# A change to a kernel

A Trainium2 kernel in raw Bass. Each change is traced through the code before it is run; then its result is given, and at the end why.

## The inputs

From the reference program:

~~~python
kernel_name = 'mk_dlrm_tower_d1_rec_r8_9862b5'
~~~

The reference program's inputs, by name, type and shape:

~~~text
dense_ctx: float32 [2048, 16]
ids: int32 [2048, 27]
tbl_0: float32 [125000, 128]
tbl_1: float32 [12500, 128]
tbl_2: float32 [12500, 128]
tbl_3: float32 [1250, 128]
tbl_4: float32 [1000, 128]
tbl_5: float32 [1000, 128]
tbl_6: float32 [12500, 128]
tbl_7: float32 [1000, 128]
tbl_8: float32 [12500, 128]
tbl_9: float32 [12500, 128]
tbl_10: float32 [1250, 128]
tbl_11: float32 [1000, 128]
tbl_12: float32 [1250, 128]
tbl_13: float32 [1000, 128]
tbl_14: float32 [1250, 128]
tbl_15: float32 [12500, 128]
tbl_16: float32 [1000, 128]
tbl_17: float32 [12500, 128]
tbl_18: float32 [1000, 128]
tbl_19: float32 [1250, 128]
tbl_20: float32 [1250, 128]
tbl_21: float32 [1000, 128]
tbl_22: float32 [1000, 128]
tbl_23: float32 [1000, 128]
tbl_24: float32 [1250, 128]
tbl_25: float32 [1000, 128]
tbl_26: float32 [1000, 128]
W_top1: float32 [367, 512]
b_top1: float32 [512]
W_top2: float32 [512, 256]
b_top2: float32 [256]
W_top3: float32 [256, 1]
~~~

## The kernel

This version passes the check below.

~~~python
import concourse.bass as bass
from concourse import mybir
from contextlib import ExitStack
BATCH = 2048
FEATURES = 27
TABLE_ROWS = [125000, 12500, 12500, 1250, 1000, 1000, 12500, 1000, 12500, 12500, 1250, 1000, 1250, 1000, 1250, 12500,
              1000, 12500, 1000, 1250, 1250, 1000, 1000, 1000, 1250, 1000, 1000]
DIM = 128
DENSE = 16
HIDDEN1 = 512
HIDDEN2 = 256
P = 128
N_LOOKUP = 10
LOOKUP_ROWS = min(TABLE_ROWS)
LOOKUP = [f for f in range(FEATURES) if TABLE_ROWS[f] == LOOKUP_ROWS][:N_LOOKUP]
GATHER = [f for f in range(FEATURES) if f not in LOOKUP]
PART_ROWS = 8
LOOKUP_PARTS = LOOKUP_ROWS // PART_ROWS
EVEN_PARTS = LOOKUP_PARTS // 16 * 16
TABLE_LOADS = 2 * 16
ORDER = GATHER + LOOKUP
CHUNK = 256
N_CHUNKS = BATCH // CHUNK
GROUP = 4
LANE = CHUNK // GROUP
HALVES = CHUNK // P
COLS = GROUP * FEATURES
HALF_LANE = LANE // HALVES
DIST = (FEATURES - 1) // 2
N_TILES = (9, 9, 8)
K_TILES = len(N_TILES)
PAIR_ROWS = N_TILES[0] * DIST
DENSE_ROWS = (P - PAIR_ROWS, DENSE - (P - PAIR_ROWS), 0)
K_ROWS = tuple(PAIR_ROWS + d for d in DENSE_ROWS)
SLOT_SIZES = (4, 4, 3, 3, 3)
SLOTS = [list(range(sum(SLOT_SIZES[:g]), sum(SLOT_SIZES[:g + 1]))) for g in range(len(SLOT_SIZES))]
N_GATHERS = HALVES * len(SLOTS)
T_PER_BANK = 4
N_GRAMS = LANE // T_PER_BANK
HALF_GRAMS = N_GRAMS // HALVES
GRAMS_EACH = N_GRAMS // 2
UNIT_ROWS = 2
UNITS_PER_TABLE = PART_ROWS // UNIT_ROWS
N_UNITS = N_LOOKUP * UNITS_PER_TABLE
UNIT_RING = 4
ID_PARTS = 5
TABLES_PER_PART = N_LOOKUP // ID_PARTS
UNITS_PER_PART = N_UNITS // ID_PARTS
LOOKUP_BANKS = 2
GATHER_BANKS = 2
STAGES = 4
TABLES_AHEAD = 2
LAYERS = ("layer1", "layer2", "layer3")
EARLY_UNITS = 12
SPLIT_AT = 0.5
LAYERS_AT = (0.66, 0.80, 0.92)
GRAMS_FROM, GRAMS_TO = 0.12, 0.56
def merged(*timed):
    return [event for at, event in sorted((pair for events in timed for pair in events), key=lambda pair: pair[0])]
def spread(events, first=0.0, end=1.0, offset=0.5):
    return [(first + (end - first) * (n + offset) / len(events), event) for n, event in enumerate(events)]
def grams_of(c, h):
    return [("gram", c, h * HALF_GRAMS + b) for b in range(HALF_GRAMS)]
def gathers_of(c, h):
    return [("gather", c, h * len(SLOTS) + g) for g in range(len(SLOTS))]
def first_order():
    return merged(spread([("unit", 0, u) for u in range(N_UNITS)]), spread(gathers_of(0, 0), 0.05, 0.75))
def half_order(c, h):
    if h == 0:
        return merged(spread([("unit", c, u) for u in range(EARLY_UNITS, N_UNITS)]), spread(gathers_of(c, 0), offset=0.6),
                      spread(grams_of(c - 1, 1), GRAMS_FROM, GRAMS_TO))
    events = [spread([("unit", c + 1, u) for u in range(EARLY_UNITS)]), spread(gathers_of(c, 1), offset=0.6),
              spread(grams_of(c, 0), GRAMS_FROM, GRAMS_TO)]
    if c > 0:
        events.append([(SPLIT_AT, ("split", c - 1, None))])
        events.append(list(zip(LAYERS_AT, [(layer, c - 1, None) for layer in LAYERS])))
    return merged(*events)
def last_order():
    c = N_CHUNKS - 1
    order = half_order(c, 0)
    order += merged(spread(gathers_of(c, 1), offset=0.9), spread(grams_of(c, 0), 0.0, 0.5))
    order.append(("split", c - 1, None))
    order += grams_of(c, 1)
    order += [(layer, c - 1, None) for layer in LAYERS]
    return order + [(part, c, None) for part in ("split",) + LAYERS]
def dlrm_tower(nc, dense_t, ids, lookup_ids, tables, w1, b1, w2, b2, w3, y_out):
    fp32, fp32r, i32 = mybir.dt.float32, mybir.dt.float32r, mybir.dt.int32
    ALU, ACT = mybir.AluOpType, mybir.ActivationFunctionType
    o1_tiles, o2_tiles = HIDDEN1 // P, HIDDEN2 // P
    LAYER_BANKS = 2
    TILES_PER_BANK = o1_tiles // LAYER_BANKS
    with ExitStack() as ctx:
        def sbuf(name, shape, dt=fp32):
            return ctx.enter_context(nc.sbuf_tensor(name, shape, dt))
        def psum(name):
            return ctx.enter_context(nc.psum_tensor(name, [P, 512], fp32))
        def semaphore(name):
            return ctx.enter_context(nc.semaphore(name))
        x_dram = nc.dram_tensor("gram_dram", [2, FEATURES, FEATURES, GROUP, LANE], fp32, kind="Internal").ap()
        identity = sbuf("identity", [P, P])
        index = [sbuf(f"index{p}", [P, HALVES, FEATURES], i32) for p in range(2)]
        rows = [sbuf(f"rows{g}", [P, len(SLOTS[g]) * DIM]) for g in range(len(SLOTS))]
        table_hi = sbuf("table_hi", [LOOKUP_PARTS, N_LOOKUP, PART_ROWS, DIM], fp32r)
        table_lo = sbuf("table_lo", [LOOKUP_PARTS, N_LOOKUP, PART_ROWS, DIM], fp32r)
        row_number_int = sbuf("row_number_int", [P, PART_ROWS], i32)
        row_number = sbuf("row_number", [P, PART_ROWS])
        ids_all = [sbuf(f"ids_all{part}", [P, TABLES_PER_PART, CHUNK], i32) for part in range(ID_PARTS)]
        one_hot = [sbuf(f"one_hot{i}", [LOOKUP_PARTS, UNIT_ROWS, CHUNK], fp32r) for i in range(UNIT_RING)]
        emb = [sbuf(f"emb{p}", [P, LANE, FEATURES, GROUP]) for p in range(2)]
        gram = sbuf("gram", [COLS, FEATURES, GROUP, HALF_LANE])
        z = sbuf("z", [P, K_TILES, CHUNK])
        z_hi = sbuf("z_hi", [P, K_TILES, CHUNK], fp32r)
        z_lo = sbuf("z_lo", [P, K_TILES, CHUNK], fp32r)
        w1_hi = sbuf("w1_hi", [P, K_TILES, HIDDEN1], fp32r)
        w1_lo = sbuf("w1_lo", [P, K_TILES, HIDDEN1], fp32r)
        STAGE_COLS = STAGES * PART_ROWS * DIM
        w1_flat = emb[1][:, :, :, :].rearrange("p t f s -> p (t f s)")[:, STAGE_COLS:STAGE_COLS + K_TILES * HIDDEN1]
        w1_sb = w1_flat.rearrange("p (k o) -> p k o", k=K_TILES)
        w2_sb = sbuf("w2_sb", [P, o1_tiles, HIDDEN2])
        w3_sb = sbuf("w3_sb", [P, o2_tiles])
        b1_sb = sbuf("b1_sb", [P, o1_tiles])
        b2_sb = sbuf("b2_sb", [P, o2_tiles])
        h1 = sbuf("h1", [P, o1_tiles, CHUNK])
        h2 = sbuf("h2", [P, o2_tiles, CHUNK])
        y_sb = sbuf("y_sb", [1, CHUNK])
        gather_ps = [psum(f"gather_ps{i}") for i in range(GATHER_BANKS)]
        lookup_ps = [psum(f"lookup_ps{i}")[:, 0:CHUNK] for i in range(LOOKUP_BANKS)]
        gram_ps = [psum(f"gram_ps{i}") for i in range(2)]
        layer_ps = [psum(f"layer_ps{i}") for i in range(LAYER_BANKS)]
        w1_in = semaphore("w1_in")
        weights_in = semaphore("weights_in")
        ident_zero = semaphore("ident_zero")
        consts_ready = semaphore("consts_ready")
        row_number_ready = semaphore("row_number_ready")
        stage_in = [semaphore(f"stage_in{i}") for i in range(STAGES)]
        table_hi_ready = semaphore("table_hi_ready")
        table_lo_ready = semaphore("table_lo_ready")
        index_ready = [semaphore(f"index_ready{p}") for p in range(2)]
        rows_in = [semaphore(f"rows_in{g}") for g in range(len(SLOTS))]
        transposed = semaphore("transposed")
        gather_out = semaphore("gather_out")
        ids_ready = [semaphore(f"ids_ready{part}") for part in range(ID_PARTS)]
        unit_ready = semaphore("unit_ready")
        unit_free = semaphore("unit_free")
        lookup_out = semaphore("lookup_out")
        gram_full = semaphore("gram_full")
        gram_out_act = semaphore("gram_out_act")
        gram_out_dve = semaphore("gram_out_dve")
        x_written = semaphore("x_written")
        z_ready = semaphore("z_ready")
        z_cleared = semaphore("z_cleared")
        z_hi_ready = semaphore("z_hi_ready")
        z_split = semaphore("z_split")
        w1_hi_ready = semaphore("w1_hi_ready")
        w1_split = semaphore("w1_split")
        l1_full = semaphore("l1_full")
        h1_ready = semaphore("h1_ready")
        l2_full = semaphore("l2_full")
        h2_ready = semaphore("h2_ready")
        l3_full = semaphore("l3_full")
        y_ready = semaphore("y_ready")
        y_stored = semaphore("y_stored")
        sp_passed = semaphore("sp_passed")
        pool_passed = semaphore("pool_passed")
        act_passed = semaphore("act_passed")
        ROWS_FREE = len(SLOTS)
        GATHER_FREE = GATHER_BANKS
        LOOKUP_FREE = LOOKUP_BANKS
        GRAM_FREE = 1
        DMA_FREE = 16
        SPLIT_FREE = 1
        W1_EVEN = PAIR_ROWS // 16 * 16 - 16
        W1_LOADS = 2 * 16 * K_TILES
        WEIGHT_LOADS = 16 * 4
        X_WRITES = 16 * GROUP
        Z_READS = 16 * (K_TILES + 3)
        def settle(engine):
            passed = {nc.sync: sp_passed, nc.gpsimd: pool_passed, nc.scalar: act_passed}
            engine.sem_inc(passed[engine], 1)
        def copy_grams(copy, b, done):
            src = gram_ps[b % 2][0:COLS, 0:T_PER_BANK * COLS].rearrange("m (t n s) -> m n s t", s=GROUP, n=FEATURES)
            t = b % HALF_GRAMS * T_PER_BANK
            copy(gram[:, :, :, t:t + T_PER_BANK], src).then_inc(done, 1)
        def stage(i):
            flat = emb[1][:, :, :, :].rearrange("p t f s -> p (t f s)")
            return flat[0:LOOKUP_PARTS, i * PART_ROWS * DIM:(i + 1) * PART_ROWS * DIM]
        loop_order = [event for c in (1, 2) for h in range(HALVES) for event in half_order(c, h)]
        block = ctx.enter_context(nc.Block())
        @block.sync
        def _(sp):
            sp.sem_inc(x_written, DMA_FREE)
            sp.sem_inc(z_ready, DMA_FREE)
            def load_index(c, p):
                src = ids[bass.ds(c * CHUNK, CHUNK), :].rearrange("(h p) f -> p h f", p=P)
                sp.dma_start(index[p][:, :, :], src).then_inc(index_ready[p], 16)
            def load_ids(c, part):
                src = lookup_ids[part * TABLES_PER_PART:(part + 1) * TABLES_PER_PART, bass.ds(c * CHUNK, CHUNK)]
                sp.dma_start(ids_all[part][:, :, :], src.partition_broadcast(P)).then_inc(ids_ready[part], 16)
            def load_table(k):
                src = tables[LOOKUP[k]].rearrange("(p r) d -> p (r d)", r=PART_ROWS)
                for part in (slice(0, EVEN_PARTS), slice(EVEN_PARTS, LOOKUP_PARTS)):
                    sp.dma_start(stage(k % STAGES)[part, :], src[part, :]).then_inc(stage_in[k % STAGES], 16)
            def prefetch_ids(c, part):
                sp.wait_ge(unit_ready, (c - 1) * N_UNITS + (part + 1) * UNITS_PER_PART)
                settle(sp)
                load_ids(c, part)
            def prefetch_index(c, p):
                sp.wait_ge(transposed, (c - 1) * N_GATHERS + ROWS_FREE)
                settle(sp)
                load_index(c, p)
            def load_dense(c):
                sp.wait_ge(z_split, c + SPLIT_FREE)
                settle(sp)
                sp.dma_start(z[PAIR_ROWS:K_ROWS[0], 0, :],
                             dense_t[0:DENSE_ROWS[0], bass.ds(c * CHUNK, CHUNK)]).then_inc(z_ready, 16)
                sp.dma_start(z[PAIR_ROWS:K_ROWS[1], 1, :],
                             dense_t[DENSE_ROWS[0]:DENSE, bass.ds(c * CHUNK, CHUNK)]).then_inc(z_ready, 16)
            def store_grams(c, p, h):
                sp.wait_ge(gram_out_act, c * GRAMS_EACH + (h + 1) * GRAMS_EACH // HALVES + GRAM_FREE)
                sp.wait_ge(gram_out_dve, c * GRAMS_EACH + (h + 1) * GRAMS_EACH // HALVES + GRAM_FREE)
                settle(sp)
                t_half = slice(h * HALF_LANE, (h + 1) * HALF_LANE)
                for s in range(GROUP):
                    sp.dma_start(x_dram[p, :, :, s, t_half], gram[s:COLS:GROUP, :, s, :]).then_inc(x_written, 16)
            def load_pairs(c, p):
                sp.wait_ge(x_written, (c + 1) * HALVES * X_WRITES + DMA_FREE)
                settle(sp)
                diagonal, base = (FEATURES + 1) * CHUNK, p * FEATURES * FEATURES * CHUNK
                for k in range(K_TILES):
                    src = bass.AP(x_dram.tensor, base + sum(N_TILES[:k]) * diagonal + CHUNK,
                                  [[diagonal, N_TILES[k]], [CHUNK, DIST], [1, CHUNK]])
                    sp.dma_start(z[0:N_TILES[k] * DIST, k, :], src).then_inc(z_ready, 16)
                src = bass.AP(x_dram.tensor, base + (DIST + 1) * CHUNK, [[diagonal, DIST], [1, CHUNK]])
                sp.dma_start(z[N_TILES[2] * DIST:PAIR_ROWS, 2, :], src).then_inc(z_ready, 16)
            load_index(0, 0)
            load_table(0)
            load_ids(0, 0)
            load_table(1)
            k0 = 0
            for k in range(K_TILES):
                for part in (slice(0, W1_EVEN), slice(W1_EVEN, K_ROWS[k])):
                    sp.dma_start(w1_sb[part, k, :], w1[k0 + part.start:k0 + part.stop, :]).then_inc(w1_in, 16)
                k0 += K_ROWS[k]
            for k in range(2, STAGES):
                load_table(k)
                load_ids(0, k - 1)
            load_index(1, 1)
            for k in range(STAGES, N_LOOKUP):
                sp.wait_ge(table_hi_ready, k - STAGES + 1)
                sp.wait_ge(table_lo_ready, k - STAGES + 1)
                load_table(k)
                if k - 1 < ID_PARTS:
                    load_ids(0, k - 1)
            for part in range(ID_PARTS):
                prefetch_ids(1, part)
            sp.dma_start(w2_sb[:, :, :], w2.rearrange("(k p) o -> p k o", p=P)).then_inc(weights_in, 16)
            sp.dma_start(w3_sb[:, :], w3).then_inc(weights_in, 16)
            sp.dma_start(b1_sb[:, :], b1).then_inc(weights_in, 16)
            sp.dma_start(b2_sb[:, :], b2).then_inc(weights_in, 16)
            store_grams(0, 0, 0)
            sp.wait_ge(z_cleared, 1)
            def step(c, p):
                prefetch_index(c + 1, 1 - p)
                for part in range(ID_PARTS // 2):
                    prefetch_ids(c + 1, part)
                store_grams(c - 1, 1 - p, 1)
                load_dense(c - 1)
                load_pairs(c - 1, 1 - p)
                for part in range(ID_PARTS // 2, ID_PARTS):
                    prefetch_ids(c + 1, part)
                sp.wait_ge(z_ready, (c - 1) * Z_READS + DMA_FREE)
                store_grams(c, p, 0)
            with sp.Fori(0, N_CHUNKS // 2 - 1) as i:
                step(i * 2 + 1, 1)
                step(i * 2 + 2, 0)
            last = N_CHUNKS - 1
            store_grams(last - 1, 0, 1)
            load_dense(last - 1)
            load_pairs(last - 1, 0)
            sp.wait_ge(z_ready, (last - 1) * Z_READS + DMA_FREE)
            for h in range(HALVES):
                store_grams(last, 1, h)
            load_dense(last)
            load_pairs(last, 1)
            sp.wait_ge(y_stored, 16 * N_CHUNKS + DMA_FREE)
        @block.gpsimd
        def _(pool):
            def gathers(c, p, use):
                pool.wait_ge(index_ready[p], (use + 1) * 16)
                settle(pool)
                for k in range(N_GATHERS):
                    h, g = divmod(k, len(SLOTS))
                    pool.wait_ge(transposed, c * N_GATHERS + k + 1)
                    settle(pool)
                    for j, n in enumerate(SLOTS[g]):
                        f = ORDER[n]
                        pool.indirect_dma_start(
                            rows[g][:, j * DIM:(j + 1) * DIM], None, tables[f],
                            bass.IndirectOffsetOnAxis(index[p][:, h, f:f + 1], 0)).then_inc(rows_in[g], 16)
            nc.gpsimd.iota(row_number_int[:, :], [[1, PART_ROWS]], base=0, channel_multiplier=PART_ROWS
                           ).then_inc(consts_ready, 1)
            nc.gpsimd.memset(identity[:, :], 0.0).then_inc(ident_zero, 1)
            pool.wait_ge(ident_zero, 1)
            nc.gpsimd.affine_select(out=identity[:, :], in_=identity[:, :], compare_op=ALU.not_equal, fill=1.0,
                                    base=0, pattern=[[-1, P]], channel_multiplier=1).then_inc(consts_ready, 1)
            with pool.Fori(0, N_CHUNKS // 2) as i:
                gathers(i * 2, 0, i)
                gathers(i * 2 + 1, 1, i)
        @block.tensor
        def _(pe):
            pe.sem_inc(transposed, ROWS_FREE)
            pe.sem_inc(unit_free, UNIT_RING)
            pe.sem_inc(l1_full, LAYER_BANKS)
            def gather(c, k):
                g = k % len(SLOTS)
                pe.wait_ge(rows_in[g], (c * HALVES + k // len(SLOTS) + 1) * 16 * len(SLOTS[g]))
                pe.wait_ge(gather_out, c * N_GATHERS + k + 1)
                for j in range(len(SLOTS[g])):
                    last = nc.tensor.transpose(gather_ps[k % GATHER_BANKS][:, j * P:(j + 1) * P],
                                               rows[g][:, j * DIM:(j + 1) * DIM], identity[:, :])
                last.then_inc(transposed, 1)
            def lookup_unit(c, u):
                k, part = divmod(u, UNITS_PER_TABLE)
                if part == 0:
                    pe.wait_ge(lookup_out, c * N_LOOKUP + k + 1)
                pe.wait_ge(unit_ready, c * N_UNITS + u + 1)
                for r in range(UNIT_ROWS):
                    row = part * UNIT_ROWS + r
                    for table in (table_hi, table_lo):
                        last = nc.tensor.matmul(lookup_ps[k % LOOKUP_BANKS], table[:, k, row, :],
                                                one_hot[u % UNIT_RING][:, r, :],
                                                start=(row == 0 and table is table_hi),
                                                stop=(row == PART_ROWS - 1 and table is table_lo))
                last.then_inc(unit_free, 1)
            def gram_bank(c, p, b):
                if b % HALF_GRAMS == 0:
                    h = b // HALF_GRAMS
                    pe.wait_ge(gather_out, (c * HALVES + h + 1) * len(SLOTS) + GATHER_FREE)
                    pe.wait_ge(lookup_out, (c + 1) * N_LOOKUP + LOOKUP_FREE)
                pe.wait_ge(gram_out_dve if b % 2 else gram_out_act, c * GRAMS_EACH + b // 2 + 1)
                for t in range(T_PER_BANK):
                    group = emb[p][:, b * T_PER_BANK + t, :, :].rearrange("d f s -> d (f s)")
                    last = nc.tensor.matmul(gram_ps[b % 2][0:COLS, t * COLS:(t + 1) * COLS], group, group,
                                            start=True, stop=True)
                last.then_inc(gram_full, 1)
            def layer1(c):
                pe.wait_ge(z_split, c + 1 + SPLIT_FREE)
                pe.wait_ge(y_ready, c + 1)
                for bank in range(LAYER_BANKS):
                    for j in range(TILES_PER_BANK):
                        o = bank * TILES_PER_BANK + j
                        halves = ((w1_hi, z_hi), (w1_hi, z_lo), (w1_lo, z_hi))
                        products = [(k, w_half, z_half) for k in range(K_TILES) for w_half, z_half in halves]
                        for n, (k, w_half, z_half) in enumerate(products):
                            last = nc.tensor.matmul(layer_ps[bank][:, j * CHUNK:(j + 1) * CHUNK],
                                                    w_half[0:K_ROWS[k], k, o * P:(o + 1) * P],
                                                    z_half[0:K_ROWS[k], k, :],
                                                    start=(n == 0), stop=(n == len(products) - 1))
                    last.then_inc(l1_full, 1)
            def layer2(c):
                for o in range(o2_tiles):
                    for k in range(o1_tiles):
                        if o == 0 and k % TILES_PER_BANK == 0:
                            pe.wait_ge(h1_ready, c * LAYER_BANKS + k // TILES_PER_BANK + 1)
                        last = nc.tensor.matmul(layer_ps[o][:, 0:CHUNK], w2_sb[:, k, o * P:(o + 1) * P], h1[:, k, :],
                                                start=(k == 0), stop=(k == o1_tiles - 1))
                    last.then_inc(l2_full, 1)
            def layer3(c):
                for k in range(o2_tiles):
                    pe.wait_ge(h2_ready, c * o2_tiles + k + 1)
                    last = nc.tensor.matmul(layer_ps[0][0:1, 0:CHUNK], w3_sb[:, k:k + 1], h2[:, k, :],
                                            start=(k == 0), stop=(k == o2_tiles - 1))
                last.then_inc(l3_full, 1)
            def run(c0, p0, order):
                for what, c, k in order:
                    if what == "gram":
                        gram_bank(c0 + c, (p0 + c) % 2, k)
                    elif what == "gather":
                        gather(c0 + c, k)
                    elif what == "unit":
                        lookup_unit(c0 + c, k)
                    elif what == "layer1":
                        layer1(c0 + c)
                    elif what == "layer2":
                        layer2(c0 + c)
                    elif what == "layer3":
                        layer3(c0 + c)
            pe.wait_ge(consts_ready, 2)
            for what, c, k in first_order():
                if what == "gather":
                    gather(c, k)
                else:
                    if c == 0 and k % UNITS_PER_TABLE == 0:
                        pe.wait_ge(table_hi_ready, k // UNITS_PER_TABLE + 1)
                        pe.wait_ge(table_lo_ready, k // UNITS_PER_TABLE + 1)
                    lookup_unit(c, k)
            run(0, 0, half_order(0, 1))
            pe.wait_ge(weights_in, WEIGHT_LOADS)
            pe.wait_ge(w1_split, 1)
            with pe.Fori(0, N_CHUNKS // 2 - 1) as i:
                run(i * 2, 0, loop_order)
            run(0, 0, last_order())
        @block.scalar
        def _(act):
            act.sem_inc(gather_out, GATHER_FREE)
            act.sem_inc(lookup_out, LOOKUP_FREE)
            act.sem_inc(gram_out_act, GRAM_FREE)
            act.sem_inc(y_ready, 1)
            act.sem_inc(y_stored, DMA_FREE)
            def copy_gather(c, p, k):
                h, g = divmod(k, len(SLOTS))
                n0, n = SLOTS[g][0], len(SLOTS[g])
                act.wait_ge(transposed, c * N_GATHERS + k + 1 + ROWS_FREE)
                dst = emb[p][:, h * HALF_LANE:(h + 1) * HALF_LANE, n0:n0 + n, :].rearrange("d t f s -> d f t s")
                src = gather_ps[k % GATHER_BANKS][:, 0:n * P].rearrange("d (f t s) -> d f t s", f=n, s=GROUP)
                nc.scalar.activation(dst, src, ACT.Copy).then_inc(gather_out, 1)
            def copy_lookup(c, p, k):
                act.wait_ge(unit_free, c * N_UNITS + (k + 1) * UNITS_PER_TABLE + UNIT_RING)
                src = lookup_ps[k % LOOKUP_BANKS].rearrange("d (t s) -> d t s", s=GROUP)
                nc.scalar.activation(emb[p][:, :, len(GATHER) + k, :], src, ACT.Copy).then_inc(lookup_out, 1)
            def relu1(c):
                for bank in range(LAYER_BANKS):
                    act.wait_ge(l1_full, (c + 1) * LAYER_BANKS + bank + 1)
                    for j in range(TILES_PER_BANK):
                        o = bank * TILES_PER_BANK + j
                        last = nc.scalar.activation(h1[:, o, :], layer_ps[bank][:, j * CHUNK:(j + 1) * CHUNK],
                                                    ACT.Relu, bias=b1_sb[:, o:o + 1])
                    last.then_inc(h1_ready, 1)
            def relu2(c):
                for o in range(o2_tiles):
                    act.wait_ge(l2_full, c * o2_tiles + o + 1)
                    nc.scalar.activation(h2[:, o, :], layer_ps[o][:, 0:CHUNK], ACT.Relu, bias=b2_sb[:, o:o + 1]
                                         ).then_inc(h2_ready, 1)
            def copy_y(c):
                act.wait_ge(l3_full, c + 1)
                act.wait_ge(y_stored, c * 16 + DMA_FREE)
                nc.scalar.activation(y_sb[:, :], layer_ps[0][0:1, 0:CHUNK], ACT.Copy).then_inc(y_ready, 1)
                act.wait_ge(y_ready, c + 2)
                settle(act)
                act.dma_start(y_out[bass.ds(c * CHUNK, CHUNK), :].rearrange("b o -> o b"),
                              y_sb[:, :]).then_inc(y_stored, 16)
            def run(c0, p0, order):
                for what, c, k in order:
                    if what == "gram":
                        if k % HALF_GRAMS == 0:
                            act.wait_ge(x_written, ((c0 + c) * HALVES + k // HALF_GRAMS) * X_WRITES + DMA_FREE)
                        if k % 2 == 0:
                            act.wait_ge(gram_full, (c0 + c) * N_GRAMS + k + 1)
                            copy_grams(nc.scalar.copy, k, gram_out_act)
                    elif what == "gather":
                        copy_gather(c0 + c, (p0 + c) % 2, k)
                    elif what == "unit":
                        if k % UNITS_PER_TABLE == UNITS_PER_TABLE - 1:
                            copy_lookup(c0 + c, (p0 + c) % 2, k // UNITS_PER_TABLE)
                    elif what == "layer1":
                        relu1(c0 + c)
                    elif what == "layer2":
                        relu2(c0 + c)
                    elif what == "layer3":
                        copy_y(c0 + c)
            def table_high(k):
                act.wait_ge(stage_in[k % STAGES], (k // STAGES + 1) * TABLE_LOADS)
                nc.scalar.activation(table_hi[:, k, :, :].rearrange("p r d -> p (r d)"), stage(k % STAGES), ACT.Copy
                                     ).then_inc(table_hi_ready, 1)
            for n in range(TABLES_AHEAD):
                table_high(n)
            act.wait_ge(w1_in, W1_LOADS)
            for k in range(K_TILES):
                last = nc.scalar.activation(w1_hi[0:K_ROWS[k], k, :], w1_sb[0:K_ROWS[k], k, :], ACT.Copy)
            last.then_inc(w1_hi_ready, 1)
            for what, c, k in first_order():
                table, part = divmod(k, UNITS_PER_TABLE)
                if what == "gather":
                    copy_gather(c, c, k)
                elif part == UNITS_PER_TABLE - 1:
                    if table + TABLES_AHEAD < N_LOOKUP:
                        table_high(table + TABLES_AHEAD)
                    copy_lookup(c, c, table)
            act.wait_ge(table_lo_ready, N_LOOKUP)
            act.wait_ge(w1_split, 1)
            run(0, 0, half_order(0, 1))
            act.wait_ge(weights_in, WEIGHT_LOADS)
            with act.Fori(0, N_CHUNKS // 2 - 1) as i:
                run(i * 2, 0, loop_order)
            run(0, 0, last_order())
        @block.vector
        def _(dve):
            dve.sem_inc(gram_out_dve, GRAM_FREE)
            dve.sem_inc(z_split, SPLIT_FREE)
            def make_unit(c, u):
                k, part = divmod(u, UNITS_PER_TABLE)
                if u % UNITS_PER_PART == 0:
                    dve.wait_ge(ids_ready[u // UNITS_PER_PART], (c + 1) * 16)
                dve.wait_ge(unit_free, c * N_UNITS + u + 1)
                table_ids = ids_all[u // UNITS_PER_PART][0:LOOKUP_PARTS, k % TABLES_PER_PART, :]
                for r in range(UNIT_ROWS):
                    row = part * UNIT_ROWS + r
                    last = nc.vector.tensor_scalar(one_hot[u % UNIT_RING][:, r, :], table_ids,
                                                   row_number[0:LOOKUP_PARTS, row:row + 1], None, ALU.is_equal)
                last.then_inc(unit_ready, 1)
            def table_low(k):
                dve.wait_ge(table_hi_ready, k + 1)
                nc.vector.tensor_tensor(table_lo[:, k, :, :].rearrange("p r d -> p (r d)"), stage(k % STAGES),
                                        table_hi[:, k, :, :].rearrange("p r d -> p (r d)").bitcast(fp32),
                                        ALU.subtract).then_inc(table_lo_ready, 1)
            def split_z(c):
                dve.wait_ge(z_ready, (c + 1) * Z_READS + DMA_FREE)
                dve.wait_ge(l1_full, (c + 1) * LAYER_BANKS)
                nc.vector.tensor_copy(z_hi[:, :, :], z[:, :, :]).then_inc(z_hi_ready, 1)
                dve.wait_ge(z_hi_ready, c + 1)
                nc.vector.tensor_tensor(z_lo[:, :, :], z[:, :, :], z_hi[:, :, :].bitcast(fp32), ALU.subtract
                                        ).then_inc(z_split, 1)
            def run(c0, order, end=None):
                for what, c, k in order:
                    if what == "gram":
                        if k % HALF_GRAMS == 0:
                            dve.wait_ge(x_written, ((c0 + c) * HALVES + k // HALF_GRAMS) * X_WRITES + DMA_FREE)
                        if k % 2 == 1:
                            dve.wait_ge(gram_full, (c0 + c) * N_GRAMS + k + 1)
                            copy_grams(nc.vector.tensor_copy, k, gram_out_dve)
                    elif what == "unit":
                        ahead, u = divmod(k + UNIT_RING, N_UNITS)
                        if end is None or (c + ahead) * N_UNITS + u < end:
                            make_unit(c0 + c + ahead, u)
                    elif what == "split":
                        split_z(c0 + c)
            nc.vector.memset(z[:, :, :], 0.0).then_inc(z_cleared, 1)
            dve.wait_ge(consts_ready, 1)
            nc.vector.tensor_copy(row_number[:, :], row_number_int[:, :]).then_inc(row_number_ready, 1)
            dve.wait_ge(row_number_ready, 1)
            for k in range(N_LOOKUP):
                if k == TABLES_AHEAD:
                    dve.wait_ge(w1_hi_ready, 1)
                    for n in range(K_TILES):
                        last = nc.vector.tensor_tensor(w1_lo[0:K_ROWS[n], n, :], w1_sb[0:K_ROWS[n], n, :],
                                                       w1_hi[0:K_ROWS[n], n, :].bitcast(fp32), ALU.subtract)
                    last.then_inc(w1_split, 1)
                table_low(k)
                for u in range(k * UNITS_PER_TABLE, (k + 1) * UNITS_PER_TABLE):
                    make_unit(0, u)
            for u in range(UNIT_RING):
                make_unit(1, u)
            run(0, half_order(0, 1))
            with dve.Fori(0, N_CHUNKS // 2 - 1) as i:
                run(i * 2, loop_order)
            run(0, last_order(), N_CHUNKS * N_UNITS)
def layer1_row_order():
    order, dense = [], FEATURES * (FEATURES - 1) // 2
    for k in range(K_TILES):
        n0 = sum(N_TILES[:k])
        elements = [n * (FEATURES + 1) + d for n in range(n0, n0 + N_TILES[k]) for d in range(1, DIST + 1)]
        if k == 2:
            elements += [n * (FEATURES + 1) + DIST + 1 for n in range(DIST)]
        for m, n in (divmod(e, FEATURES) for e in elements):
            hi, lo = max(ORDER[n], ORDER[m]), min(ORDER[n], ORDER[m])
            order.append(hi * (hi - 1) // 2 + lo)
        order += list(range(dense, dense + DENSE_ROWS[k]))
        dense += DENSE_ROWS[k]
    return order
def kernel(**inputs):
    import numpy as np
    import concourse.bacc as bacc
    from concourse.bass_utils import run_bass_kernel_spmd
    def columns(v):
        return np.ascontiguousarray(np.asarray(v).reshape(-1, P).T)
    ids = (np.asarray(inputs["ids"]).reshape(N_CHUNKS, GROUP, LANE, FEATURES).transpose(0, 2, 1, 3)
           .reshape(BATCH, FEATURES))
    nc = bacc.Bacc("TRN2", target_bir_lowering=False, num_devices=1, dynamic_dma_scratch_size=8192)
    arrays = {
        "dense_t": np.ascontiguousarray(np.asarray(inputs["dense_ctx"]).T),
        "ids": np.ascontiguousarray(ids),
        "lookup_ids": np.ascontiguousarray(ids.T[LOOKUP]),
        "w1": np.ascontiguousarray(np.asarray(inputs["W_top1"])[layer1_row_order()]),
        "b1": columns(inputs["b_top1"]),
        "w2": np.asarray(inputs["W_top2"]),
        "b2": columns(inputs["b_top2"]),
        "w3": columns(inputs["W_top3"]),
    }
    for f in range(FEATURES):
        arrays[f"tbl_{f}"] = np.asarray(inputs[f"tbl_{f}"])
    aps = {k: nc.dram_tensor(k, v.shape, mybir.dt.from_np(v.dtype), kind="ExternalInput").ap()
           for k, v in arrays.items()}
    y = nc.dram_tensor("y", (BATCH, 1), mybir.dt.float32, kind="ExternalOutput").ap()
    dlrm_tower(nc, aps["dense_t"], aps["ids"], aps["lookup_ids"], [aps[f"tbl_{f}"] for f in range(FEATURES)],
               aps["w1"], aps["b1"], aps["w2"], aps["b2"], aps["w3"], y)
    result = run_bass_kernel_spmd(nc, [arrays], core_ids=[0])
    return result.results[0]["y"]
~~~

## The check

Each version is built for the chip and then run in the instruction-level simulator with its race detector on. The run must end, and the outputs must be finite and agree with the reference within bounds. A version can fail by a data race, a semaphore race, a deadlock, NaN or inf, wrong values, a read of memory that it has not written, or a refusal by the build. The simulator fills memory that was never written with NaN and refuses most reads of bytes that still belong to an earlier tile.

## Change 1, to the kernel above

~~~diff
--- before.py
+++ after.py
@@ -46,15 +46,15 @@
 ID_PARTS = 5
 TABLES_PER_PART = N_LOOKUP // ID_PARTS
 UNITS_PER_PART = N_UNITS // ID_PARTS
+LATE_PART = 4
 LOOKUP_BANKS = 2
 GATHER_BANKS = 2
 STAGES = 4
 TABLES_AHEAD = 2
-LAYERS = ("layer1", "layer2", "layer3")
-EARLY_UNITS = 12
-SPLIT_AT = 0.5
-LAYERS_AT = (0.66, 0.80, 0.92)
-GRAMS_FROM, GRAMS_TO = 0.12, 0.56
+LAYERS = ("split", "layer1", "layer2", "layer3")
+EARLY_UNITS = 24
+GRAMS_FROM, GRAMS_TO = 0.08, 0.94
+LAYERS_AT = (0.40, 0.62, 0.78, 0.90)
 def merged(*timed):
     return [event for at, event in sorted((pair for events in timed for pair in events), key=lambda pair: pair[0])]
 def spread(events, first=0.0, end=1.0, offset=0.5):
@@ -66,23 +66,20 @@
 def first_order():
     return merged(spread([("unit", 0, u) for u in range(N_UNITS)]), spread(gathers_of(0, 0), 0.05, 0.75))
 def half_order(c, h):
-    if h == 0:
-        return merged(spread([("unit", c, u) for u in range(EARLY_UNITS, N_UNITS)]), spread(gathers_of(c, 0), offset=0.6),
-                      spread(grams_of(c - 1, 1), GRAMS_FROM, GRAMS_TO))
-    events = [spread([("unit", c + 1, u) for u in range(EARLY_UNITS)]), spread(gathers_of(c, 1), offset=0.6),
-              spread(grams_of(c, 0), GRAMS_FROM, GRAMS_TO)]
-    if c > 0:
-        events.append([(SPLIT_AT, ("split", c - 1, None))])
-        events.append(list(zip(LAYERS_AT, [(layer, c - 1, None) for layer in LAYERS])))
+    if h == 1:
+        return merged(spread([("unit", c + 1, u) for u in range(EARLY_UNITS)]), spread(gathers_of(c, 1), offset=0.6),
+                      spread(grams_of(c, 0), GRAMS_FROM, GRAMS_TO))
+    events = [spread([("unit", c, u) for u in range(EARLY_UNITS, N_UNITS)]), spread(gathers_of(c, 0), offset=0.6),
+              spread(grams_of(c - 1, 1), GRAMS_FROM, GRAMS_TO)]
+    if c > 1:
+        events.append([(at, (layer, c - 2, None)) for at, layer in zip(LAYERS_AT, LAYERS)])
     return merged(*events)
 def last_order():
     c = N_CHUNKS - 1
-    order = half_order(c, 0)
-    order += merged(spread(gathers_of(c, 1), offset=0.9), spread(grams_of(c, 0), 0.0, 0.5))
-    order.append(("split", c - 1, None))
+    order = merged(spread(gathers_of(c, 1), offset=0.9), spread(grams_of(c, 0), 0.0, 0.4),
+                   spread([(layer, c - 1, None) for layer in LAYERS], 0.4, 0.8))
     order += grams_of(c, 1)
-    order += [(layer, c - 1, None) for layer in LAYERS]
-    return order + [(part, c, None) for part in ("split",) + LAYERS]
+    return order + [(layer, c, None) for layer in LAYERS]
 def dlrm_tower(nc, dense_t, ids, lookup_ids, tables, w1, b1, w2, b2, w3, y_out):
     fp32, fp32r, i32 = mybir.dt.float32, mybir.dt.float32r, mybir.dt.int32
     ALU, ACT = mybir.AluOpType, mybir.ActivationFunctionType
@@ -107,7 +104,7 @@
         ids_all = [sbuf(f"ids_all{part}", [P, TABLES_PER_PART, CHUNK], i32) for part in range(ID_PARTS)]
         one_hot = [sbuf(f"one_hot{i}", [LOOKUP_PARTS, UNIT_ROWS, CHUNK], fp32r) for i in range(UNIT_RING)]
         emb = [sbuf(f"emb{p}", [P, LANE, FEATURES, GROUP]) for p in range(2)]
-        gram = sbuf("gram", [COLS, FEATURES, GROUP, HALF_LANE])
+        gram = [sbuf(f"gram{h}", [COLS, FEATURES, GROUP, HALF_LANE]) for h in range(HALVES)]
         z = sbuf("z", [P, K_TILES, CHUNK])
         z_hi = sbuf("z_hi", [P, K_TILES, CHUNK], fp32r)
         z_lo = sbuf("z_lo", [P, K_TILES, CHUNK], fp32r)
@@ -120,9 +117,11 @@
         w3_sb = sbuf("w3_sb", [P, o2_tiles])
         b1_sb = sbuf("b1_sb", [P, o1_tiles])
         b2_sb = sbuf("b2_sb", [P, o2_tiles])
-        h1 = sbuf("h1", [P, o1_tiles, CHUNK])
-        h2 = sbuf("h2", [P, o2_tiles, CHUNK])
-        y_sb = sbuf("y_sb", [1, CHUNK])
+        h1_rest = sbuf("h1_rest", [P, o1_tiles - K_TILES, CHUNK])
+        h1 = [z[:, k, :] for k in range(K_TILES)] + [h1_rest[:, k, :] for k in range(o1_tiles - K_TILES)]
+        h2_first = sbuf("h2_first", [P, CHUNK])
+        h2 = [h2_first[:, :], h1[0]]
+        y_sb = h1_rest[0:1, 0, :]
         gather_ps = [psum(f"gather_ps{i}") for i in range(GATHER_BANKS)]
         lookup_ps = [psum(f"lookup_ps{i}")[:, 0:CHUNK] for i in range(LOOKUP_BANKS)]
         gram_ps = [psum(f"gram_ps{i}") for i in range(2)]
@@ -146,7 +145,7 @@
         gram_full = semaphore("gram_full")
         gram_out_act = semaphore("gram_out_act")
         gram_out_dve = semaphore("gram_out_dve")
-        x_written = semaphore("x_written")
+        x_written = [semaphore(f"x_written{h}") for h in range(HALVES)]
         z_ready = semaphore("z_ready")
         z_cleared = semaphore("z_cleared")
         z_hi_ready = semaphore("z_hi_ready")
@@ -168,7 +167,8 @@
         LOOKUP_FREE = LOOKUP_BANKS
         GRAM_FREE = 1
         DMA_FREE = 16
-        SPLIT_FREE = 1
+        L1_FREE = LAYER_BANKS
+        L3_FREE = 1
         W1_EVEN = PAIR_ROWS // 16 * 16 - 16
         W1_LOADS = 2 * 16 * K_TILES
         WEIGHT_LOADS = 16 * 4
@@ -179,23 +179,25 @@
             engine.sem_inc(passed[engine], 1)
         def copy_grams(copy, b, done):
             src = gram_ps[b % 2][0:COLS, 0:T_PER_BANK * COLS].rearrange("m (t n s) -> m n s t", s=GROUP, n=FEATURES)
-            t = b % HALF_GRAMS * T_PER_BANK
-            copy(gram[:, :, :, t:t + T_PER_BANK], src).then_inc(done, 1)
+            h, t = b // HALF_GRAMS, b % HALF_GRAMS * T_PER_BANK
+            copy(gram[h][:, :, :, t:t + T_PER_BANK], src).then_inc(done, 1)
         def stage(i):
             flat = emb[1][:, :, :, :].rearrange("p t f s -> p (t f s)")
             return flat[0:LOOKUP_PARTS, i * PART_ROWS * DIM:(i + 1) * PART_ROWS * DIM]
-        loop_order = [event for c in (1, 2) for h in range(HALVES) for event in half_order(c, h)]
+        first_steps = half_order(0, 1) + half_order(1, 0)
+        loop_steps = [event for c in (1, 2) for event in half_order(c, 1) + half_order(c + 1, 0)]
         block = ctx.enter_context(nc.Block())
         @block.sync
         def _(sp):
-            sp.sem_inc(x_written, DMA_FREE)
+            for h in range(HALVES):
+                sp.sem_inc(x_written[h], DMA_FREE)
             sp.sem_inc(z_ready, DMA_FREE)
             def load_index(c, p):
-                src = ids[bass.ds(c * CHUNK, CHUNK), :].rearrange("(h p) f -> p h f", p=P)
-                sp.dma_start(index[p][:, :, :], src).then_inc(index_ready[p], 16)
+                sp.dma_start(index[p][:, :, :].rearrange("p h f -> p (h f)"), ids[bass.ds(c * P, P), :]).then_inc(index_ready[p], 16)
             def load_ids(c, part):
-                src = lookup_ids[part * TABLES_PER_PART:(part + 1) * TABLES_PER_PART, bass.ds(c * CHUNK, CHUNK)]
-                sp.dma_start(ids_all[part][:, :, :], src.partition_broadcast(P)).then_inc(ids_ready[part], 16)
+                src = lookup_ids[bass.ds(c, 1), part, :].rearrange("c b -> (c b)")
+                sp.dma_start(ids_all[part][:, :, :].rearrange("p k b -> p (k b)"), src.partition_broadcast(P)
+                             ).then_inc(ids_ready[part], 16)
             def load_table(k):
                 src = tables[LOOKUP[k]].rearrange("(p r) d -> p (r d)", r=PART_ROWS)
                 for part in (slice(0, EVEN_PARTS), slice(EVEN_PARTS, LOOKUP_PARTS)):
@@ -209,7 +211,7 @@
                 settle(sp)
                 load_index(c, p)
             def load_dense(c):
-                sp.wait_ge(z_split, c + SPLIT_FREE)
+                sp.wait_ge(l3_full, c + L3_FREE)
                 settle(sp)
                 sp.dma_start(z[PAIR_ROWS:K_ROWS[0], 0, :],
                              dense_t[0:DENSE_ROWS[0], bass.ds(c * CHUNK, CHUNK)]).then_inc(z_ready, 16)
@@ -221,9 +223,10 @@
                 settle(sp)
                 t_half = slice(h * HALF_LANE, (h + 1) * HALF_LANE)
                 for s in range(GROUP):
-                    sp.dma_start(x_dram[p, :, :, s, t_half], gram[s:COLS:GROUP, :, s, :]).then_inc(x_written, 16)
+                    sp.dma_start(x_dram[p, :, :, s, t_half], gram[h][s:COLS:GROUP, :, s, :]).then_inc(x_written[h], 16)
             def load_pairs(c, p):
-                sp.wait_ge(x_written, (c + 1) * HALVES * X_WRITES + DMA_FREE)
+                for h in range(HALVES):
+                    sp.wait_ge(x_written[h], (c + 1) * X_WRITES + DMA_FREE)
                 settle(sp)
                 diagonal, base = (FEATURES + 1) * CHUNK, p * FEATURES * FEATURES * CHUNK
                 for k in range(K_TILES):
@@ -257,19 +260,22 @@
             sp.dma_start(w3_sb[:, :], w3).then_inc(weights_in, 16)
             sp.dma_start(b1_sb[:, :], b1).then_inc(weights_in, 16)
             sp.dma_start(b2_sb[:, :], b2).then_inc(weights_in, 16)
-            store_grams(0, 0, 0)
             sp.wait_ge(z_cleared, 1)
+            def next_chunk(c, p):
+                prefetch_index(c + 2, p)
+                for part in range(LATE_PART - 1):
+                    prefetch_ids(c + 2, part)
+                store_grams(c, p, 0)
+                prefetch_ids(c + 2, LATE_PART - 1)
             def step(c, p):
-                prefetch_index(c + 1, 1 - p)
-                for part in range(ID_PARTS // 2):
+                store_grams(c - 1, 1 - p, 1)
+                for part in range(LATE_PART, ID_PARTS):
                     prefetch_ids(c + 1, part)
-                store_grams(c - 1, 1 - p, 1)
                 load_dense(c - 1)
                 load_pairs(c - 1, 1 - p)
-                for part in range(ID_PARTS // 2, ID_PARTS):
-                    prefetch_ids(c + 1, part)
                 sp.wait_ge(z_ready, (c - 1) * Z_READS + DMA_FREE)
-                store_grams(c, p, 0)
+                next_chunk(c, p)
+            next_chunk(0, 0)
             with sp.Fori(0, N_CHUNKS // 2 - 1) as i:
                 step(i * 2 + 1, 1)
                 step(i * 2 + 2, 0)
@@ -282,6 +288,9 @@
                 store_grams(last, 1, h)
             load_dense(last)
             load_pairs(last, 1)
+            for part in range(LATE_PART):
+                sp.wait_ge(ids_ready[part], (N_CHUNKS + 1) * 16)
+            sp.wait_ge(index_ready[N_CHUNKS % 2], (N_CHUNKS // 2 + 1) * 16)
             sp.wait_ge(y_stored, 16 * N_CHUNKS + DMA_FREE)
         @block.gpsimd
         def _(pool):
@@ -310,7 +319,8 @@
         def _(pe):
             pe.sem_inc(transposed, ROWS_FREE)
             pe.sem_inc(unit_free, UNIT_RING)
-            pe.sem_inc(l1_full, LAYER_BANKS)
+            pe.sem_inc(l1_full, L1_FREE)
+            pe.sem_inc(l3_full, L3_FREE)
             def gather(c, k):
                 g = k % len(SLOTS)
                 pe.wait_ge(rows_in[g], (c * HALVES + k // len(SLOTS) + 1) * 16 * len(SLOTS[g]))
@@ -344,7 +354,7 @@
                                             start=True, stop=True)
                 last.then_inc(gram_full, 1)
             def layer1(c):
-                pe.wait_ge(z_split, c + 1 + SPLIT_FREE)
+                pe.wait_ge(z_split, c + 1)
                 pe.wait_ge(y_ready, c + 1)
                 for bank in range(LAYER_BANKS):
                     for j in range(TILES_PER_BANK):
@@ -362,13 +372,13 @@
                     for k in range(o1_tiles):
                         if o == 0 and k % TILES_PER_BANK == 0:
                             pe.wait_ge(h1_ready, c * LAYER_BANKS + k // TILES_PER_BANK + 1)
-                        last = nc.tensor.matmul(layer_ps[o][:, 0:CHUNK], w2_sb[:, k, o * P:(o + 1) * P], h1[:, k, :],
+                        last = nc.tensor.matmul(layer_ps[o][:, 0:CHUNK], w2_sb[:, k, o * P:(o + 1) * P], h1[k],
                                                 start=(k == 0), stop=(k == o1_tiles - 1))
                     last.then_inc(l2_full, 1)
             def layer3(c):
                 for k in range(o2_tiles):
                     pe.wait_ge(h2_ready, c * o2_tiles + k + 1)
-                    last = nc.tensor.matmul(layer_ps[0][0:1, 0:CHUNK], w3_sb[:, k:k + 1], h2[:, k, :],
+                    last = nc.tensor.matmul(layer_ps[0][0:1, 0:CHUNK], w3_sb[:, k:k + 1], h2[k],
                                             start=(k == 0), stop=(k == o2_tiles - 1))
                 last.then_inc(l3_full, 1)
             def run(c0, p0, order):
@@ -394,11 +404,11 @@
                         pe.wait_ge(table_hi_ready, k // UNITS_PER_TABLE + 1)
                         pe.wait_ge(table_lo_ready, k // UNITS_PER_TABLE + 1)
                     lookup_unit(c, k)
-            run(0, 0, half_order(0, 1))
+            run(0, 0, first_steps)
             pe.wait_ge(weights_in, WEIGHT_LOADS)
             pe.wait_ge(w1_split, 1)
             with pe.Fori(0, N_CHUNKS // 2 - 1) as i:
-                run(i * 2, 0, loop_order)
+                run(i * 2, 0, loop_steps)
             run(0, 0, last_order())
         @block.scalar
         def _(act):
@@ -419,31 +429,31 @@
                 src = lookup_ps[k % LOOKUP_BANKS].rearrange("d (t s) -> d t s", s=GROUP)
                 nc.scalar.activation(emb[p][:, :, len(GATHER) + k, :], src, ACT.Copy).then_inc(lookup_out, 1)
             def relu1(c):
+                act.wait_ge(y_stored, c * 16 + DMA_FREE)
                 for bank in range(LAYER_BANKS):
-                    act.wait_ge(l1_full, (c + 1) * LAYER_BANKS + bank + 1)
+                    act.wait_ge(l1_full, c * LAYER_BANKS + bank + 1 + L1_FREE)
                     for j in range(TILES_PER_BANK):
                         o = bank * TILES_PER_BANK + j
-                        last = nc.scalar.activation(h1[:, o, :], layer_ps[bank][:, j * CHUNK:(j + 1) * CHUNK],
+                        last = nc.scalar.activation(h1[o], layer_ps[bank][:, j * CHUNK:(j + 1) * CHUNK],
                                                     ACT.Relu, bias=b1_sb[:, o:o + 1])
                     last.then_inc(h1_ready, 1)
             def relu2(c):
                 for o in range(o2_tiles):
                     act.wait_ge(l2_full, c * o2_tiles + o + 1)
-                    nc.scalar.activation(h2[:, o, :], layer_ps[o][:, 0:CHUNK], ACT.Relu, bias=b2_sb[:, o:o + 1]
+                    nc.scalar.activation(h2[o], layer_ps[o][:, 0:CHUNK], ACT.Relu, bias=b2_sb[:, o:o + 1]
                                          ).then_inc(h2_ready, 1)
             def copy_y(c):
-                act.wait_ge(l3_full, c + 1)
-                act.wait_ge(y_stored, c * 16 + DMA_FREE)
-                nc.scalar.activation(y_sb[:, :], layer_ps[0][0:1, 0:CHUNK], ACT.Copy).then_inc(y_ready, 1)
+                act.wait_ge(l3_full, c + 1 + L3_FREE)
+                nc.scalar.activation(y_sb, layer_ps[0][0:1, 0:CHUNK], ACT.Copy).then_inc(y_ready, 1)
                 act.wait_ge(y_ready, c + 2)
                 settle(act)
                 act.dma_start(y_out[bass.ds(c * CHUNK, CHUNK), :].rearrange("b o -> o b"),
-                              y_sb[:, :]).then_inc(y_stored, 16)
+                              y_sb).then_inc(y_stored, 16)
             def run(c0, p0, order):
                 for what, c, k in order:
                     if what == "gram":
-                        if k % HALF_GRAMS == 0:
-                            act.wait_ge(x_written, ((c0 + c) * HALVES + k // HALF_GRAMS) * X_WRITES + DMA_FREE)
+                        if k % HALF_GRAMS == 0 and c > 0:
+                            act.wait_ge(x_written[k // HALF_GRAMS], (c0 + c) * X_WRITES + DMA_FREE)
                         if k % 2 == 0:
                             act.wait_ge(gram_full, (c0 + c) * N_GRAMS + k + 1)
                             copy_grams(nc.scalar.copy, k, gram_out_act)
@@ -478,15 +488,14 @@
                     copy_lookup(c, c, table)
             act.wait_ge(table_lo_ready, N_LOOKUP)
             act.wait_ge(w1_split, 1)
-            run(0, 0, half_order(0, 1))
+            run(0, 0, first_steps)
             act.wait_ge(weights_in, WEIGHT_LOADS)
             with act.Fori(0, N_CHUNKS // 2 - 1) as i:
-                run(i * 2, 0, loop_order)
+                run(i * 2, 0, loop_steps)
             run(0, 0, last_order())
         @block.vector
         def _(dve):
             dve.sem_inc(gram_out_dve, GRAM_FREE)
-            dve.sem_inc(z_split, SPLIT_FREE)
             def make_unit(c, u):
                 k, part = divmod(u, UNITS_PER_TABLE)
                 if u % UNITS_PER_PART == 0:
@@ -505,7 +514,7 @@
                                         ALU.subtract).then_inc(table_lo_ready, 1)
             def split_z(c):
                 dve.wait_ge(z_ready, (c + 1) * Z_READS + DMA_FREE)
-                dve.wait_ge(l1_full, (c + 1) * LAYER_BANKS)
+                dve.wait_ge(l1_full, c * LAYER_BANKS + L1_FREE)
                 nc.vector.tensor_copy(z_hi[:, :, :], z[:, :, :]).then_inc(z_hi_ready, 1)
                 dve.wait_ge(z_hi_ready, c + 1)
                 nc.vector.tensor_tensor(z_lo[:, :, :], z[:, :, :], z_hi[:, :, :].bitcast(fp32), ALU.subtract
@@ -513,8 +522,8 @@
             def run(c0, order, end=None):
                 for what, c, k in order:
                     if what == "gram":
-                        if k % HALF_GRAMS == 0:
-                            dve.wait_ge(x_written, ((c0 + c) * HALVES + k // HALF_GRAMS) * X_WRITES + DMA_FREE)
+                        if k % HALF_GRAMS == 0 and c > 0:
+                            dve.wait_ge(x_written[k // HALF_GRAMS], (c0 + c) * X_WRITES + DMA_FREE)
                         if k % 2 == 1:
                             dve.wait_ge(gram_full, (c0 + c) * N_GRAMS + k + 1)
                             copy_grams(nc.vector.tensor_copy, k, gram_out_dve)
@@ -540,9 +549,9 @@
                     make_unit(0, u)
             for u in range(UNIT_RING):
                 make_unit(1, u)
-            run(0, half_order(0, 1))
+            run(0, first_steps)
             with dve.Fori(0, N_CHUNKS // 2 - 1) as i:
-                run(i * 2, loop_order)
+                run(i * 2, loop_steps)
             run(0, last_order(), N_CHUNKS * N_UNITS)
 def layer1_row_order():
     order, dense = [], FEATURES * (FEATURES - 1) // 2
@@ -564,12 +573,15 @@
     def columns(v):
         return np.ascontiguousarray(np.asarray(v).reshape(-1, P).T)
     ids = (np.asarray(inputs["ids"]).reshape(N_CHUNKS, GROUP, LANE, FEATURES).transpose(0, 2, 1, 3)
-           .reshape(BATCH, FEATURES))
+           .reshape(N_CHUNKS, CHUNK, FEATURES))
+    ids = np.concatenate([ids, ids[:1]])
     nc = bacc.Bacc("TRN2", target_bir_lowering=False, num_devices=1, dynamic_dma_scratch_size=8192)
     arrays = {
         "dense_t": np.ascontiguousarray(np.asarray(inputs["dense_ctx"]).T),
-        "ids": np.ascontiguousarray(ids),
-        "lookup_ids": np.ascontiguousarray(ids.T[LOOKUP]),
+        "ids": np.ascontiguousarray(ids.reshape(N_CHUNKS + 1, HALVES, P, FEATURES).transpose(0, 2, 1, 3)
+                                    .reshape((N_CHUNKS + 1) * P, HALVES * FEATURES)),
+        "lookup_ids": np.ascontiguousarray(ids[:, :, LOOKUP].transpose(0, 2, 1)
+                                           .reshape(N_CHUNKS + 1, ID_PARTS, TABLES_PER_PART * CHUNK)),
         "w1": np.ascontiguousarray(np.asarray(inputs["W_top1"])[layer1_row_order()]),
         "b1": columns(inputs["b_top1"]),
         "w2": np.asarray(inputs["W_top2"]),
~~~

### Trace

**Step 1, hunks in order.**
- Constants: `EARLY_UNITS` 12 to 24, `LATE_PART = 4`, and `LAYERS` gains "split".
- `half_order` and `last_order`: layers of c-2 now sit in half 0, and the last part has no units.
- Buffers: `gram` becomes two. `h1` becomes three slices of `z` plus `h1_rest`, `h2[1]` is `h1[0]`, and `y_sb` is a row of `h1_rest`.
- Semaphores: `x_written` is split per half. The `z_split` preset is removed and an `l3_full` preset of 1 is added.
- SP: new load layouts, `next_chunk`, a reordered `step`, and end waits.
- PE, ACT and DVE: new thresholds, and `c > 0` guards.
- Host: nine id chunks, rearranged.

**Step 2, space.** Bytes per partition:
- identity 512, index 432, rows 17*512 = 8704
- tables 81920, row numbers 64, ids 10240, one_hot 8192
- emb 55296, gram 2*13824 = 27648
- z, z_hi and z_lo 9216; w1 halves 12288
- w2 4096, small weights 32, h1_rest 1024, h2_first 1024

The sum is 220688. The Trainium skill's SBUF page gives 224 KiB active, 229376. Less the kernel's 8192 scratch, that leaves 221184, so 496 bytes are spare. Rounding the small tensors to 32 bytes adds about 80. It fits narrowly; any further hidden reservation is not shown.

**Step 3, event coverage.** `first_steps` gives units(1,0..39), gathers (0,1) and (1,0), and grams(0,0..15). Trip i=0 has relative c=1,2: gathers (1,1),(2,0),(2,1),(3,0), units of 2 and 3, grams of 1 and 2, and layers of 0 and 1. Trip i=2 reaches gathers (7,0), units of 7, grams of 6, and layers 4 and 5. `last_order` adds gathers (7,1), grams of 7, and layers 6 and 7. Each event occurs once.

**Step 4, DVE running ahead.** Trip i=2 has events (7,36..39), and `divmod(k + UNIT_RING, N_UNITS)` makes units (8,0..3), since the loop passes no `end`. Can their waits be met? `ids_ready[0] >= 9*16 = 144` needs a ninth load. `next_chunk(6)` issues `prefetch_ids(8, 0)` after unit_ready 288. `unit_free` is asked for 321..324; the preset 4 plus 320 units gives 324, the last from unit (7,39). Nobody reads those one_hot writes. The host array has chunk 8 by `np.concatenate([ids, ids[:1]])`, so the address is in bounds: row 8 of the 9 in `lookup_ids`.

**Step 5, end waits on SP.** Parts 0..3 load chunks 0..8, giving 144 = (8+1)*16. `index_ready[0]` gets chunks 0,2,4,6,8, giving 80 = 5*16. Part 4 loads chunks 0..7 only, and each is consumed by DVE.

**Step 6, data layouts.** The index host shape is (9,2,128,27), transposed to (9,128,2,27) and flattened to 54 columns, which matches "p (h f)". Lookup ids are (9,10,256) reshaped to (9,5,512); part = k//2 and k%2 match `ids_all[u // 8][..., k % 2, :]`. The slice `[ds(c,1), part, :]` is [1,512], flattened, then broadcast to 128 partitions.

**Step 7, z shared with h1.** DVE reads z twice in `split_z(c)` and then increments `z_split`. PE `layer1` waits `z_split >= c+1`, and ACT `relu1` waits `l1_full >= 2c+bank+3`, so ACT writes z after both reads. Layer1 itself reads z_hi and z_lo. SP's `load_dense(c)` waits `l3_full >= c+1`. For c=0 the preset meets it and `z_cleared` covers the memset. For c=1 it needs layer3(0), whose completion follows layer2's reads and the read of h2[1]. `load_pairs` follows on the same queue. Does a stale row matter? Rows 122..127 of k=1 and 117..127 of k=2 now hold relu results instead of zeros. Those values are finite, and layer1 reads only `0:K_ROWS[k]` = 122 and 117, all of which the DMAs rewrite: 117+5, and 104+13.

**Step 8, h2[1] and y_sb.** `relu2` o=1 writes h1[0] after `l2_full >= 2c+2`, when layer2's o=0 and o=1 groups have both read it. `layer3` k=1 waits `h2_ready >= 2c+2`. h2_first was last read by layer3(c-1), ahead of layer2(c) on PE, whose matmuls complete in program order. `copy_y` writes h1_rest after `l3_full >= c+2`, with layer2 finished. The output DMA waits y_ready. `relu1(c+1)` waits `y_stored >= (c+1)*16+16`, the full count, before it overwrites h1_rest.

**Step 9, z_hi and layer banks.** DVE waits `l1_full >= 2c+2`: the preset for c=0, both banks of layer1(0) for c=1. layer1 waits `y_ready >= c+1`, after copy_y(c-1) has read layer_ps[0]; relu2's bank-1 read precedes that on ACT. No bank conflict arises.

**Step 10, gram buffers.** Is a wait lost through `and c > 0`? That c is relative; it is 0 only in `first_steps`, the first use of each buffer. Loop values are 1 and 2, and last is 7. For chunk 1 half 0 the threshold is 64+16, store(0,0) complete. Both copying engines test at k=0 and k=8. The next store on that semaphore follows these copies, so no later increment can fill the count.

**Step 11, x_dram.** `load_pairs(c)` waits both halves at (c+1)*64+16; SP issues chunk c+1's stores afterwards. Store(c,0) reuses the slot of c-2, and `z_ready >= (c-1)*96+16` precedes it. Could load(c-1)'s increments fill that count? `load_dense(c-1)` was issued after layer3(c-2), which followed split_z(c-2)'s wait on the same full count, so the count is already complete. For 7 the threshold 592 covers chunks 0..5.

**Step 12, emb.** copy_lookup(c+1) in half 1 of c reuses chunk c-1's buffer. PE's grams(c-1,8..15) lie in half_order(c,0), ahead of those units, and ACT waits `unit_free` from the later PE matmul. Chunk 1's first writes to emb[1] follow `table_lo_ready` 10 and `w1_split`.

**Step 13, deadlock.** In `first_steps` DVE makes (2,0) and needs ids(2,0). SP `next_chunk(0)` first wants transposed 15, from gathers (0,1) in the earlier half, then unit_ready 48; both are earlier. Its last wait, unit_ready 72, is DVE event (1,27), at 0.22 of the half. In step(s), store(s-1,1) needs grams from half_order(s,0), part 4 needs unit (s,39) from event 35, and load_dense needs layer3(s-2) at 0.90 of that half. The following `next_chunk(s)` serves ids(s+2,0) for event (s+1,36), at 0.78. Split(s-1) at 0.40 of half_order(s+1,0) needs the pairs of step(s), issued before. Part 3 of s+1 was loaded in next_chunk(s-1). In the tail, split(6) needs load_pairs(6), which needs grams(6,1) and layer3(5), both in trip 2; load_dense(7) needs layer3(6), before grams(7,1). No cycle appears.

**Step 14, prefetch overwrites.** index[p] for s+2 is written after transposed (s+1)*10+5, meaning every gather of chunk s has landed. ids_all parts are overwritten after unit_ready (s+1)*40+8(part+1), when DVE has read them.

**Step 15, weighing.** No fault was found. The riskiest new access is relu1 writing z, closed by `pe.wait_ge(z_split, c + 1)` before the fill and `sp.wait_ge(l3_full, c + L3_FREE)` before the next load. The remaining risk is the narrow SBUF margin. The forecast is a pass.

Verdict before the run: it passes the check (chance of passing: 86 in 100).

### Result

The version passed the check. It also gave the right result on a Trainium2 chip.

## Why change 1 passed

A near version failed with a semaphore race:

~~~text
SemaphoreRace: DVE (I-3567) waits for semaphore $131 x_written >= 80, which can be met by SP (I-134) (incremented it to 32), SP (I-135) (incremented it to 48), SP (I-136) (incremented it to 64), SP (I-137) (incremented it to 80) and also by SP (I-155) (incremented it to 96), SP (I-156) (incremented it to 112), SP (I-157) (incremented it to 128), SP (I-158) (incremented it to 144): on hardware the wait may pass after either.
~~~

From that version to this one (the hunks that bear on the fault; one other is left out):

~~~diff
--- before.py
+++ after.py
@@ -146,5 +146,5 @@
         gram_out_act = semaphore("gram_out_act")
         gram_out_dve = semaphore("gram_out_dve")
-        x_written = semaphore("x_written")
+        x_written = [semaphore(f"x_written{h}") for h in range(HALVES)]
         z_ready = semaphore("z_ready")
         z_cleared = semaphore("z_cleared")
@@ -190,5 +190,6 @@
         @block.sync
         def _(sp):
-            sp.sem_inc(x_written, DMA_FREE)
+            for h in range(HALVES):
+                sp.sem_inc(x_written[h], DMA_FREE)
             sp.sem_inc(z_ready, DMA_FREE)
             def load_index(c, p):
@@ -223,7 +224,8 @@
                 t_half = slice(h * HALF_LANE, (h + 1) * HALF_LANE)
                 for s in range(GROUP):
-                    sp.dma_start(x_dram[p, :, :, s, t_half], gram[h][s:COLS:GROUP, :, s, :]).then_inc(x_written, 16)
+                    sp.dma_start(x_dram[p, :, :, s, t_half], gram[h][s:COLS:GROUP, :, s, :]).then_inc(x_written[h], 16)
             def load_pairs(c, p):
-                sp.wait_ge(x_written, (c + 1) * HALVES * X_WRITES + DMA_FREE)
+                for h in range(HALVES):
+                    sp.wait_ge(x_written[h], (c + 1) * X_WRITES + DMA_FREE)
                 settle(sp)
                 diagonal, base = (FEATURES + 1) * CHUNK, p * FEATURES * FEATURES * CHUNK
@@ -449,6 +454,5 @@
                     if what == "gram":
                         if k % HALF_GRAMS == 0 and c > 0:
-                            stores = (c0 + (c - 1)) * HALVES + k // HALF_GRAMS + 1
-                            act.wait_ge(x_written, stores * X_WRITES + DMA_FREE)
+                            act.wait_ge(x_written[k // HALF_GRAMS], (c0 + c) * X_WRITES + DMA_FREE)
                         if k % 2 == 0:
                             act.wait_ge(gram_full, (c0 + c) * N_GRAMS + k + 1)
@@ -520,6 +524,5 @@
                     if what == "gram":
                         if k % HALF_GRAMS == 0 and c > 0:
-                            stores = (c0 + (c - 1)) * HALVES + k // HALF_GRAMS + 1
-                            dve.wait_ge(x_written, stores * X_WRITES + DMA_FREE)
+                            dve.wait_ge(x_written[k // HALF_GRAMS], (c0 + c) * X_WRITES + DMA_FREE)
                         if k % 2 == 1:
                             dve.wait_ge(gram_full, (c0 + c) * N_GRAMS + k + 1)
~~~

Two `gram` buffers let the stores of both halves of a chunk be in flight at once: `store_grams(0, 0, 1)` needs only the copies of grams (0,8..15), not the end of `store_grams(0, 0, 0)`. The first copy of chunk 1 into `gram[0]` must know that the first store has read it.

In the near version both stores raised the one `x_written`. Preset 16 plus four DMAs of 16 gives 80, the DVE threshold. The message lists exactly those increments, 32 to 80, and then I-155 to I-158, 96 to 144, of what are by count the next four stores. Increments of the second store can therefore fill the count while the first is unfinished.

The rule is in the message and in the Trainium skill's DMA page: DMAs in flight that share a semaphore can satisfy a wait for only part of their total early; the page's cure is one semaphore per in-flight slot.

`.then_inc(x_written[h], 16)` with `x_written[k // HALF_GRAMS]` keeps it right. The next store on `x_written[0]`, (1,0), waits for the chunk 1 copies on both engines, and these follow their own wait for 80. The starting kernel was protected by its single `gram`: the copies of each half waited for the preceding store, so the next store could not be issued before that wait passed.

The trace in hindsight. The forecast was right. Step 10 decided it: threshold 64+16 for chunk 1 half 0, and "The next store on that semaphore follows these copies, so no later increment can fill the count", which is the very fault of the near version. Step 11 makes the same test for `z_ready`, with 592 = 6*96+16 confirmed.

Recounted: 220688 bytes, 496 spare before the rounding and any further reservation, `unit_free` 324, `ids_ready` 144, `index_ready` 80, `unit_ready` 72 at event (1,27).

The result settles the open doubt of step 2, that an unseen reservation might exceed the margin, since the kernel built and ran. The chip run also gave the right result.

To carry over. When a single staging buffer is split into two so that their DMA stores can overlap, check for each wait on a store whether a store of the other buffer that the wait does not count can be in flight on the same semaphore before the counted stores have ended and before the wait has passed; if so, the count does not say which store ended.
